# A change to a kernel

A Trainium2 kernel in Tile for eight cores. Each change is traced through the code before it is run; then its result is given, and at the end why.

## The inputs

From the reference program:

~~~python
kernel_name = 'mk_seq_preln_d1_jaxref_r8_926a77'
~~~

The reference program's inputs, by name, type and shape, before any split over the cores:

~~~text
L0_attn_hidden_states: bfloat16 [8, 512, 256]
L0_attn_wq: bfloat16 [256, 256]
L0_attn_wk: bfloat16 [256, 256]
L0_attn_wv: bfloat16 [256, 256]
L0_attn_wo: bfloat16 [256, 256]
L0_attn_rel_pos: bfloat16 [127, 8]
L0_ffn_w_gate_up: bfloat16 [2048, 256]
L0_ffn_w_proj: bfloat16 [256, 1024]
~~~

## The kernel

This version passes the check below.

~~~python
import math
import numpy as np
import ml_dtypes
import concourse.bass as bass
import concourse.tile as tile
from concourse import mybir
F32 = mybir.dt.float32
BF16 = mybir.dt.bfloat16
ALU = mybir.AluOpType
ACT = mybir.ActivationFunctionType
AX = mybir.AxisListType
S = 512
D = 256
NH = 32
HD = 8
NJ = 8
SQ8 = math.sqrt(8.0)
KAPPA = 2.4
BAND = 252
BLOCKS = [(0, 256), (256, 256)]
def input_shard_spec():
    ax = ("core_a", "core_b", "hbm")
    return {
        "L0_attn_hidden_states": (ax, None, None),
        "L0_ffn_w_gate_up": (ax, None),
        "L0_ffn_w_proj": (None, ax),
    }
def _constants():
    bf = np.zeros((128, 2176), np.float32)
    bf[:, 0:128] = np.eye(128)
    bf[:, 128:256] = np.eye(128)[::-1]
    selq = bf[:, 256:384]
    selk = bf[:, 384:512]
    for g in range(4):
        for i in range(8):
            selq[i, 32 * g + 24 + i] = 1.0
            selk[i, 32 * g + 24 + i] = 1.0
        selk[8, 32 * g + 8:32 * g + 16] = -2.0
        selk[8, 32 * g + 16:32 * g + 24] = 1.0
    q = np.arange(512)
    hi = bf[:, 512:1024]
    lo = bf[:, 1024:1536]
    kk = bf[:, 1536:2048]
    kk[8] = 1.0
    for r in range(2):
        for c in range(4):
            hi[4 * r + c] = q < c * 128 - 62
            lo[4 * r + c] = q > c * 128 + 189
            kk[4 * r + c] = (q // 128) == c
    f = np.zeros((128, 388), np.float32)
    j = np.arange(380)
    f[np.clip(252 - j, 0, 126), j] = 1.0
    f[0:4, 380] = 1.0
    f[4:8, 381] = 1.0
    f[:, 382] = np.where((np.arange(128) % 32) // 8 == 1, 0.0, -3e38)
    return bf.astype(ml_dtypes.bfloat16), f
def kernel(tc, ins, outs):
    nc = tc.nc
    x_in = ins["L0_attn_hidden_states"]
    wgu_in = ins["L0_ffn_w_gate_up"]
    wp_in = ins["L0_ffn_w_proj"]
    out = outs[0]
    cbf_np, cf_np = _constants()
    cbf_d = nc.inline_tensor(cbf_np, name="cbf")
    cf_d = nc.inline_tensor(cf_np, name="cf32")
    brow_d = nc.dram_tensor("brow_scratch", [1, 384], BF16)
    P = tc.sbuf_pool(name="persist", bufs=1)
    W = tc.sbuf_pool(name="work", bufs=2)
    EP = tc.sbuf_pool(name="epool", bufs=6)
    PS = tc.psum_pool(name="ps_s", bufs=2)
    PV = tc.psum_pool(name="ps_v", bufs=1)
    PM = tc.psum_pool(name="ps_m", bufs=3)
    with P as pp, W as wk, EP as ep, PS as ps, PV as pv, PM as pm:
        V, A, T, G = nc.vector, nc.scalar, nc.tensor, nc.gpsimd
        x = pp.tile([128, 4, D], BF16, name="x")
        nc.sync.dma_start(out=x[:], in_=x_in[:, :, :].rearrange("o (t p) d -> p (o t) d", p=128))
        cbf = pp.tile([128, 2176], BF16, name="cbf_sb")
        nc.scalar.dma_start(out=cbf[:], in_=cbf_d[:, :])
        wraw = {}
        for n, e in (("wq", nc.sync), ("wk", nc.scalar), ("wv", nc.sync), ("wo", nc.sync)):
            wraw[n] = pp.tile([128, 2, D], BF16, name="raw_" + n)
            e.dma_start(out=wraw[n][:], in_=ins["L0_attn_" + n][:, :].rearrange("(c p) d -> p c d", p=128))
        cf = pp.tile([128, 388], F32, name="cf_sb")
        nc.scalar.dma_start(out=cf[:], in_=cf_d[:, :])
        rp = pp.tile([127, HD], BF16, name="rp")
        nc.scalar.dma_start(out=rp[:], in_=ins["L0_attn_rel_pos"][:, :])
        rp9 = pp.tile([8, 2, HD], BF16, name="rp9")
        rpa = ins["L0_attn_rel_pos"][:, :]
        nc.sync.dma_start(out=rp9[:], in_=bass.AP(rpa.tensor, 0, [[0, 8], [126 * HD, 2], [1, HD]]))
        wg = pp.tile([128, 2, D], BF16, name="wg")
        nc.sync.dma_start(out=wg[:], in_=wgu_in[:, :].rearrange("(c p) d -> p c d", p=128))
        wpj = pp.tile([128, 2, 128], BF16, name="wpj")
        nc.sync.dma_start(out=wpj[:], in_=wp_in[:, :].rearrange("(c p) d -> p c d", p=128))
        ident = cbf[:, 0:128]
        selq = cbf[0:8, 256:384]
        selk = cbf[0:9, 384:512]
        mhi = cbf[0:8, 512:1024]
        mlo = cbf[0:8, 1024:1536]
        krow = cbf[0:9, 1536:2048]
        wqT = pp.tile([128, 2, NJ, 4, 32], BF16, name="wqT")
        wkT = pp.tile([128, 2, NJ, 4, 32], BF16, name="wkT")
        G.memset(wqT[:], 0.0)
        G.memset(wkT[:], 0.0)
        neghalf = pp.tile([128, 4], F32, name="neghalf")
        G.memset(neghalf[:], -0.5)
        vaug = pp.tile([128, 4, NH, 32], BF16, name="vaug")
        G.memset(vaug[:], 0.0)
        G.memset(vaug[:, :, :, 8:9], 1.0)
        ones = pp.tile([128, 1], BF16, name="ones")
        G.memset(ones[:], 1.0)
        def layernorm(src, n, dst, pre):
            st = wk.tile([128, n, 6], F32, name=pre + "st")
            mv = wk.tile([128, n, 2], F32, name=pre + "mv")
            ve = wk.tile([128, n], F32, name=pre + "ve")
            rs = wk.tile([128, n], F32, name=pre + "rs")
            for t in range(n):
                V.bn_stats(out=st[:, t, :], in_=src[:, t, :])
                V.bn_aggr(out=mv[:, t, :], in_=st[:, t, :])
            V.tensor_scalar(out=ve[:], in0=mv[:, :, 1], scalar1=1e-5, scalar2=None, op0=ALU.add)
            G.tensor_tensor(out=rs[:], in0=ve[:], in1=neghalf[:, 0:n], op=ALU.pow)
            for t in range(n):
                V.tensor_scalar(out=dst[:, t, :], in0=src[:, t, :], scalar1=mv[:, t, 0:1],
                                scalar2=rs[:, t:t + 1], op0=ALU.subtract, op1=ALU.mult)
        xn = pp.tile([128, 4, D], BF16, name="xn")
        layernorm(x, 4, xn, "a")
        def wtrans(n, dst):
            p = pm.tile([128, 2, D], BF16, name="m")
            for c in range(2):
                for o in range(2):
                    T.transpose(p[:, c, o * 128:(o + 1) * 128], wraw[n][:, o, c * 128:(c + 1) * 128], ident)
            V.tensor_copy(out=dst, in_=p[:])
        def wtrans_pad(n, dst, offs):
            p = pm.tile([128, 2, D], BF16, name="m")
            for c in range(2):
                for o in range(2):
                    T.transpose(p[:, c, o * 128:(o + 1) * 128], wraw[n][:, o, c * 128:(c + 1) * 128], ident)
            for c in range(2):
                for o in offs:
                    A.copy(out=dst[:, c, :, :, o:o + 8], in_=p[:, c, :].rearrange("p (j g d) -> p j g d", j=NJ, g=4))
        sqs = wk.tile([128, 2, D], F32, name="sqs")
        kn = pp.tile([128, 2], F32, name="kn")
        for c in range(2):
            A.activation(out=sqs[:, c, :], in_=wraw["wk"][:, c, :], func=ACT.Square, accum_out=kn[:, c:c + 1])
        half = pp.tile([128, 2], F32, name="half")
        G.memset(half[:], 0.5)
        G.tensor_tensor(out=kn[:], in0=kn[:], in1=half[:], op=ALU.pow)
        wraw["wqs"] = pp.tile([128, 2, D], BF16, name="raw_wqs")
        for c in range(2):
            V.tensor_scalar(out=wraw["wqs"][:, c, :], in0=wraw["wq"][:, c, :], scalar1=kn[:, c:c + 1], scalar2=KAPPA,
                            op0=ALU.mult, op1=ALU.mult)
        wtrans_pad("wq", wqT, (0,))
        wtrans_pad("wqs", wqT, (8, 16))
        wtrans_pad("wk", wkT, (0,))
        xnT = pp.tile([128, 2, S], BF16, name="xnT")
        xp = pm.tile([128, 2, S], BF16, name="m")
        for t in range(4):
            for c in range(2):
                T.transpose(xp[:, c, t * 128:(t + 1) * 128], xn[:, t, c * 128:(c + 1) * 128], ident)
        V.tensor_copy(out=xnT[:, 0, :], in_=xp[:, 0, :])
        A.copy(out=xnT[:, 1, :], in_=xp[:, 1, :])
        fr = pp.tile([8, 2], F32, name="fr")
        V.tensor_reduce(out=fr[:], in_=rp9[:], axis=AX.X, op=ALU.add)
        V.tensor_scalar(out=fr[:], in0=fr[:], scalar1=SQ8 / HD, scalar2=None, op0=ALU.mult)
        f0 = pp.tile([8, S], F32, name="f0")
        V.tensor_scalar(out=f0[:], in0=mlo, scalar1=fr[:, 0:1], scalar2=None, op0=ALU.mult)
        V.scalar_tensor_tensor(out=f0[:], in0=mhi, scalar=fr[:, 1:2], in1=f0[:], op0=ALU.mult, op1=ALU.add)
        fh = pp.tile([8, S], BF16, name="fh")
        V.tensor_copy(out=fh[:], in_=f0[:])
        fl = pp.tile([8, S], F32, name="fl")
        V.tensor_sub(out=fl[:], in0=f0[:], in1=fh[:])
        V.tensor_scalar(out=fl[:], in0=fl[:], scalar1=cf[0:8, 381:382], scalar2=None, op0=ALU.mult)
        qrow = pp.tile([8, S], BF16, name="qrow")
        V.scalar_tensor_tensor(out=qrow[:], in0=fh[:], scalar=cf[0:8, 380:381], in1=fl[:], op0=ALU.mult, op1=ALU.add)
        r = pp.tile([127, 1], F32, name="r")
        V.tensor_reduce(out=r[:], in_=rp[:], axis=AX.X, op=ALU.add)
        rrow = pm.tile([1, 380], F32, name="m")
        T.matmul(rrow[:], r[:], cf[0:127, 0:380], start=True, stop=True)
        erow = pp.tile([1, 384], BF16, name="erow")
        G.memset(erow[:], 0.0)
        A.activation(out=erow[:, 0:380], in_=rrow[:], func=ACT.Exp, scale=1.0 / HD)
        nc.sync.dma_start(out=brow_d[:, :], in_=erow[:])
        band = pp.tile([128, BAND], BF16, name="band")
        bandr = pp.tile([128, BAND], BF16, name="bandr")
        nc.sync.dma_start(out=bandr[:], in_=bass.AP(brow_d, 0, [[1, 128], [1, BAND]]))
        bandp = pm.tile([128, BAND], F32, name="m")
        T.matmul(bandp[:], cbf[:, 128:256], bandr[:], start=True, stop=True)
        V.tensor_copy(out=band[:], in_=bandp[:])
        qa, ka = [], []
        for j in range(NJ):
            for (lst, w, sel, row, nm) in ((ka, wkT, selk, krow, "ka"), (qa, wqT, selq, qrow[:], "qa")):
                t_ = pp.tile([128, S], BF16, name=f"{nm}{j}")
                p = pm.tile([128, S], F32, name="m")
                for c in range(2):
                    T.matmul(p[:], w[:, c, j, :, :].rearrange("p g d -> p (g d)"), xnT[:, c, :], start=(c == 0), stop=False)
                T.matmul(p[:], sel, row, start=False, stop=True)
                if nm == "qa":
                    V.tensor_scalar(out=t_[:], in0=p[:], scalar1=cf[:, 382:383], scalar2=None, op0=ALU.max)
                else:
                    V.tensor_copy(out=t_[:], in_=p[:])
                lst.append(t_)
            if j == 0:
                wvT = pp.tile([128, 2, D], BF16, name="wvT")
                wtrans("wv", wvT[:])
                for t in range(4):
                    p = pm.tile([128, D], F32, name="m")
                    for c in range(2):
                        T.matmul(p[:], xnT[:, c, t * 128:(t + 1) * 128], wvT[:, c, :], start=(c == 0), stop=(c == 1))
                    V.tensor_copy(out=vaug[:, t, :, 0:8], in_=p[:].rearrange("p (h d) -> p h d", d=8))
        woT = pp.tile([128, 2, D], BF16, name="woT")
        identf = pp.tile([128, 128], F32, name="identf")
        V.tensor_copy(out=identf[:], in_=ident)
        ctxn = pp.tile([128, 4, D], BF16, name="ctxn")
        h1 = pp.tile([128, 4, D], F32, name="h1")
        res = [pp.tile([128, q // 128, D], BF16, name=f"res{b}") for b, (_, q) in enumerate(BLOCKS)]
        wall = pp.tile([128, 8, 768], BF16, name="wall")
        def attention(q0, Q, j):
            ntt = Q // 128
            es = {}
            for gp in range(2):
                for cp in range(2):
                    sp = ps.tile([128, 2, 2, Q], F32, name="s")
                    for cc in range(2):
                        c = cp * 2 + cc
                        for gg in range(2):
                            g = gp * 2 + gg
                            T.matmul(sp[:, gg, cc, :], ka[j][32 * g:32 * g + 32, c * 128:(c + 1) * 128],
                                     qa[j][32 * g:32 * g + 32, q0:q0 + Q], start=True, stop=True,
                                     tile_position=(32 * g, 0))
                    e = ep.tile([128, 2, 2, Q], BF16, name="e")
                    A.activation(out=e[:], in_=sp[:], func=ACT.Exp, scale=1.0 / SQ8)
                    for cc in range(2):
                        c = cp * 2 + cc
                        lo, hi = max(q0, c * 128 - 62), min(q0 + Q, c * 128 + 190)
                        if lo < hi:
                            xo = lo - (c * 128 - 62)
                            V.tensor_tensor(out=e[:, :, cc, lo - q0:hi - q0], in0=e[:, :, cc, lo - q0:hi - q0],
                                            in1=band[:, None, xo:xo + hi - lo].broadcast_to([128, 2, hi - lo]), op=ALU.mult)
                    es[gp, cp] = e
            po = pv.tile([128, Q], F32, name="v")
            for c in range(4):
                for g in range(4):
                    h = 4 * j + g
                    T.matmul(po[32 * g:32 * g + 32, :], vaug[:, c, h, :], es[g // 2, c // 2][:, g % 2, c % 2, :],
                             start=(c == 0), stop=(c == 3), tile_position=(0, 32 * g))
            cu = wk.tile([128, Q], F32, name="cu")
            V.tensor_copy(out=cu[:], in_=po[:])
            pt = pm.tile([128, ntt, 4, 32], F32, name="m")
            for t in range(ntt):
                T.transpose(pt[:, t, :, :].rearrange("p g d -> p (g d)"), cu[:, t * 128:(t + 1) * 128], identf[:])
            rc = wk.tile([128, ntt, 4, 1], F32, name="rc")
            V.reciprocal(out=rc[:], in_=pt[:, :, :, 8:9])
            t0 = q0 // 128
            V.tensor_tensor(out=ctxn[:, t0:t0 + ntt, j * 32:(j + 1) * 32].rearrange("p t (g d) -> p t g d", g=4),
                            in0=pt[:, :, :, 0:8], in1=rc[:].broadcast_to([128, ntt, 4, 8]), op=ALU.mult)
        def quantize():
            pk = pp.tile([128, 768], BF16, name="pk")
            q_ = {}
            for nm, src, n in (("g", wg, 512), ("p", wpj, 256)):
                ng = n // 64
                w3 = src[:].rearrange("p c (g e) -> p (c g) e", e=64)
                sm = wk.tile([128, ng], F32, name="qsm")
                V.tensor_reduce(out=sm[:], in_=w3, axis=AX.X, op=ALU.add, apply_absolute_value=True)
                sc = wk.tile([128, ng], BF16, name="qsc")
                V.tensor_scalar(out=sc[:], in0=sm[:], scalar1=1.0 / 64, scalar2=None, op0=ALU.mult)
                V.tensor_scalar(out=sc[:], in0=sc[:], scalar1=1e-8, scalar2=None, op0=ALU.max)
                hp = wk.tile([128, ng], F32, name="qhp")
                V.tensor_scalar(out=hp[:], in0=sc[:], scalar1=0.5, scalar2=None, op0=ALU.mult)
                hn = wk.tile([128, ng], F32, name="qhn")
                V.tensor_scalar(out=hn[:], in0=sc[:], scalar1=-0.5, scalar2=None, op0=ALU.mult)
                ma = wk.tile([128, ng, 64], BF16, name="qma")
                mb = wk.tile([128, ng, 64], BF16, name="qmb")
                bc = lambda t: t[:].rearrange("p (g o) -> p g o", o=1).broadcast_to([128, ng, 64])
                V.tensor_tensor(out=ma[:], in0=w3, in1=bc(hp), op=ALU.is_gt)
                V.tensor_tensor(out=mb[:], in0=w3, in1=bc(hn), op=ALU.is_lt)
                G.tensor_tensor(out=ma[:], in0=ma[:], in1=mb[:], op=ALU.subtract)
                G.tensor_tensor(out=ma[:], in0=ma[:], in1=bc(sc), op=ALU.mult)
                G.tensor_tensor(out=mb[:], in0=ma[:], in1=w3, op=ALU.subtract)
                wq = wk.tile([128, ng, 64], BF16, name="qw" + nm)
                G.tensor_tensor(out=wq[:], in0=w3, in1=mb[:], op=ALU.add)
                q_[nm] = wq[:].rearrange("p g e -> p (g e)")
            p = pm.tile([128, 768], BF16, name="m")
            for c in range(2):
                for o in range(2):
                    T.transpose(p[:, c * 256 + o * 128:c * 256 + (o + 1) * 128],
                                q_["g"][:, o * 256 + c * 128:o * 256 + (c + 1) * 128], ident)
            for o in range(2):
                T.transpose(p[:, 512 + o * 128:512 + (o + 1) * 128], q_["p"][:, o * 128:(o + 1) * 128], ident)
            V.tensor_copy(out=pk[:], in_=p[:])
            with tc.collective(replica_groups=[list(range(8))], shared_outs=[wall[:]], sems=1) as cc:
                (recv,) = cc.sems
                inc = cc.remote_dma_broadcast_einops(wall[:], pk[:], remote_sem=recv, repeat="R p f -> S p R f")
                cc.wait_inc(recv, inc, acquire=[wall[:]])
        def post(b, q0, Q):
            ntt = Q // 128
            t0 = q0 // 128
            cT = wk.tile([128, 2, Q], BF16, name="cT")
            p = pm.tile([128, 2, Q], BF16, name="m")
            for t in range(ntt):
                for c in range(2):
                    T.transpose(p[:, c, t * 128:(t + 1) * 128], ctxn[:, t0 + t, c * 128:(c + 1) * 128], ident)
            V.tensor_copy(out=cT[:], in_=p[:])
            ao = pm.tile([128, ntt, D], F32, name="m")
            for t in range(ntt):
                for c in range(2):
                    T.matmul(ao[:, t, :], cT[:, c, t * 128:(t + 1) * 128], woT[:, c, :], start=(c == 0), stop=(c == 1))
            hh = h1[:, t0:t0 + ntt, :]
            V.tensor_tensor(out=hh, in0=ao[:], in1=x[:, t0:t0 + ntt, :], op=ALU.add)
            hn = wk.tile([128, ntt, D], BF16, name="hn")
            layernorm(hh, ntt, hn, "b")
            hnT = wk.tile([128, 2, Q], BF16, name="hnT")
            p = pm.tile([128, 2, Q], BF16, name="m")
            for t in range(ntt):
                for c in range(2):
                    T.transpose(p[:, c, t * 128:(t + 1) * 128], hn[:, t, c * 128:(c + 1) * 128], ident)
            V.tensor_copy(out=hnT[:], in_=p[:])
            hT = wk.tile([128, 8, Q], BF16, name="hT")
            hs = wk.tile([128, 8, Q], BF16, name="hs")
            for i in range(8):
                gu = pm.tile([128, 2, Q], F32, name="m")
                for u in range(2):
                    for c in range(2):
                        T.matmul(gu[:, u, :], wall[:, u * 4 + i // 2, c * 256 + (i % 2) * 128:c * 256 + (i % 2) * 128 + 128],
                                 hnT[:, c, :], start=(c == 0), stop=(c == 1))
                th = wk.tile([128, Q], F32, name="th")
                A.activation(out=th[:], in_=gu[:, 0, :], func=ACT.Tanh, scale=0.5)
                a = wk.tile([128, Q], F32, name="aa")
                V.scalar_tensor_tensor(out=a[:], in0=th[:], scalar=1.0, in1=gu[:, 0, :], op0=ALU.add, op1=ALU.mult)
                V.tensor_tensor(out=hT[:, i, :], in0=a[:], in1=gu[:, 1, :], op=ALU.mult)
                G.tensor_tensor(out=hs[:, i, :], in0=hT[:, i, :], in1=hT[:, i, :], op=ALU.mult)
            yp = pm.tile([128, ntt, D], F32, name="m")
            ss = pm.tile([128, ntt], F32, name="m")
            for t in range(ntt):
                for i in range(8):
                    T.matmul(yp[:, t, :], hT[:, i, t * 128:(t + 1) * 128], wall[:, i, 512:768], start=(i == 0), stop=(i == 7))
                for i in range(8):
                    T.matmul(ss[:, t:t + 1], hs[:, i, t * 128:(t + 1) * 128], ones[:], start=(i == 0), stop=(i == 7))
            ms = wk.tile([128, ntt], F32, name="ms")
            V.tensor_scalar(out=ms[:], in0=ss[:], scalar1=1.0 / 1024, scalar2=4 * 1.1920929e-07, op0=ALU.mult, op1=ALU.add)
            rs = wk.tile([128, ntt], F32, name="rs2")
            G.tensor_tensor(out=rs[:], in0=ms[:], in1=neghalf[:, 0:ntt], op=ALU.pow)
            for t in range(ntt):
                V.scalar_tensor_tensor(out=res[b][:, t, :], in0=yp[:, t, :], scalar=rs[:, t:t + 1], in1=hh[:, t, :],
                                       op0=ALU.mult, op1=ALU.add)
            ga = pp.tile([128, 8, ntt * D], BF16, name=f"ga{b}")
            with tc.collective(replica_groups=[list(range(8))], shared_outs=[ga[:]], sems=1) as cc:
                (recv,) = cc.sems
                inc = cc.remote_dma_broadcast_einops(ga[:], res[b][:].rearrange("p t d -> p (t d)"), remote_sem=recv, repeat="R p f -> S p R f")
                cc.wait_inc(recv, inc, acquire=[ga[:]])
            for rr in range(8):
                (nc.sync if rr % 2 else nc.scalar).dma_start(
                    out=out[rr, q0:q0 + Q, :].rearrange("(t p) d -> p t d", p=128),
                    in_=ga[:, rr, :].rearrange("p (t d) -> p t d", d=D))
        for b, (q0, Q) in enumerate(BLOCKS):
            for j in range(NJ):
                attention(q0, Q, j)
            if b == 0:
                quantize()
                wtrans("wo", woT[:])
            post(b, q0, Q)
~~~

## The check

Each version is built for the chip and then run in the instruction-level simulator with its race detector on. The run must end, and the outputs must be finite and agree with the reference within bounds. A version can fail by a data race, a semaphore race, a deadlock, NaN or inf, wrong values, a read of memory that it has not written, or a refusal by the build. The simulator fills memory that was never written with NaN and refuses most reads of bytes that still belong to an earlier tile. Tile gives a tile its slot at its first write; tiles of one tag take their slots in the order in which the code first writes them, while other ready work may be reordered; a deadlock over slots is found when the kernel is built.

## Change 1, to the kernel above

~~~diff
--- before.py
+++ after.py
@@ -9,6 +9,7 @@
 ALU = mybir.AluOpType
 ACT = mybir.ActivationFunctionType
 AX = mybir.AxisListType
+ENG = mybir.EngineType
 S = 512
 D = 256
 NH = 32
@@ -17,7 +18,8 @@
 SQ8 = math.sqrt(8.0)
 KAPPA = 2.4
 BAND = 252
-BLOCKS = [(0, 256), (256, 256)]
+BLOCKS = [(0, 256), (256, 128), (384, 128)]
+GROUP = [list(range(8))]
 def input_shard_spec():
     ax = ("core_a", "core_b", "hbm")
     return {
@@ -26,88 +28,99 @@
         "L0_ffn_w_proj": (None, ax),
     }
 def _constants():
-    bf = np.zeros((128, 2176), np.float32)
-    bf[:, 0:128] = np.eye(128)
-    bf[:, 128:256] = np.eye(128)[::-1]
-    selq = bf[:, 256:384]
-    selk = bf[:, 384:512]
+    q = np.arange(512)
+    rows = np.zeros((9, 2048), np.float32)
     for g in range(4):
         for i in range(8):
-            selq[i, 32 * g + 24 + i] = 1.0
-            selk[i, 32 * g + 24 + i] = 1.0
-        selk[8, 32 * g + 8:32 * g + 16] = -2.0
-        selk[8, 32 * g + 16:32 * g + 24] = 1.0
-    q = np.arange(512)
-    hi = bf[:, 512:1024]
-    lo = bf[:, 1024:1536]
-    kk = bf[:, 1536:2048]
-    kk[8] = 1.0
+            rows[i, 32 * g + 24 + i] = 1.0
+            rows[i, 128 + 32 * g + 24 + i] = 1.0
+        rows[8, 128 + 32 * g + 8:128 + 32 * g + 16] = -2.0
+        rows[8, 128 + 32 * g + 16:128 + 32 * g + 24] = 1.0
+    rows[8, 1280:1792] = 1.0
     for r in range(2):
         for c in range(4):
-            hi[4 * r + c] = q < c * 128 - 62
-            lo[4 * r + c] = q > c * 128 + 189
-            kk[4 * r + c] = (q // 128) == c
+            rows[4 * r + c, 256:768] = q < c * 128 - 62
+            rows[4 * r + c, 768:1280] = q > c * 128 + 189
+            rows[4 * r + c, 1280:1792] = (q // 128) == c
+    eye = np.concatenate([np.eye(128), np.eye(128)[::-1]], axis=1)
     f = np.zeros((128, 388), np.float32)
+    f[0:4, 0] = 1.0
+    f[4:8, 1] = 1.0
+    f[:, 2] = np.where((np.arange(128) % 32) // 8 == 1, 0.0, -3e38)
+    f[:, 3] = -0.5
+    f[:, 4] = 0.5
     j = np.arange(380)
-    f[np.clip(252 - j, 0, 126), j] = 1.0
-    f[0:4, 380] = 1.0
-    f[4:8, 381] = 1.0
-    f[:, 382] = np.where((np.arange(128) % 32) // 8 == 1, 0.0, -3e38)
-    return bf.astype(ml_dtypes.bfloat16), f
+    f[np.clip(252 - j, 0, 126), 8 + j] = 1.0
+    bf = ml_dtypes.bfloat16
+    return rows.astype(bf), eye.astype(bf), f
 def kernel(tc, ins, outs):
     nc = tc.nc
+    V, A, T, G = nc.vector, nc.scalar, nc.tensor, nc.gpsimd
     x_in = ins["L0_attn_hidden_states"]
-    wgu_in = ins["L0_ffn_w_gate_up"]
-    wp_in = ins["L0_ffn_w_proj"]
     out = outs[0]
-    cbf_np, cf_np = _constants()
-    cbf_d = nc.inline_tensor(cbf_np, name="cbf")
+    rows_np, eye_np, cf_np = _constants()
+    rows_d = nc.inline_tensor(rows_np, name="crows")
+    eye_d = nc.inline_tensor(eye_np, name="ceye")
     cf_d = nc.inline_tensor(cf_np, name="cf32")
     brow_d = nc.dram_tensor("brow_scratch", [1, 384], BF16)
-    P = tc.sbuf_pool(name="persist", bufs=1)
-    W = tc.sbuf_pool(name="work", bufs=2)
-    EP = tc.sbuf_pool(name="epool", bufs=6)
-    PS = tc.psum_pool(name="ps_s", bufs=2)
-    PV = tc.psum_pool(name="ps_v", bufs=1)
-    PM = tc.psum_pool(name="ps_m", bufs=3)
-    with P as pp, W as wk, EP as ep, PS as ps, PV as pv, PM as pm:
-        V, A, T, G = nc.vector, nc.scalar, nc.tensor, nc.gpsimd
+    with (
+        tc.sbuf_pool(name="persist", bufs=1) as pp,
+        tc.sbuf_pool(name="work", bufs=2) as wk,
+        tc.sbuf_pool(name="epool", bufs=12) as ep,
+        tc.psum_pool(name="ps_s", bufs=2) as ps,
+        tc.psum_pool(name="ps_v", bufs=1) as pv,
+        tc.psum_pool(name="ps_m", bufs=3) as pm,
+        tc.manual_schedule(engines={ENG.PE}),
+    ):
         x = pp.tile([128, 4, D], BF16, name="x")
-        nc.sync.dma_start(out=x[:], in_=x_in[:, :, :].rearrange("o (t p) d -> p (o t) d", p=128))
-        cbf = pp.tile([128, 2176], BF16, name="cbf_sb")
-        nc.scalar.dma_start(out=cbf[:], in_=cbf_d[:, :])
+        for h in range(2):
+            nc.sync.dma_start(out=x[:, 2 * h:2 * h + 2, :],
+                              in_=x_in[0, 256 * h:256 * h + 256, :].rearrange("(t p) d -> p t d", p=128))
         wraw = {}
-        for n, e in (("wq", nc.sync), ("wk", nc.scalar), ("wv", nc.sync), ("wo", nc.sync)):
+        def load_w(n, e):
             wraw[n] = pp.tile([128, 2, D], BF16, name="raw_" + n)
             e.dma_start(out=wraw[n][:], in_=ins["L0_attn_" + n][:, :].rearrange("(c p) d -> p c d", p=128))
+        load_w("wk", nc.scalar)
+        eye = pp.tile([128, 256], BF16, name="eye")
+        nc.scalar.dma_start(out=eye[:], in_=eye_d[:, :])
+        load_w("wq", nc.sync)
         cf = pp.tile([128, 388], F32, name="cf_sb")
-        nc.scalar.dma_start(out=cf[:], in_=cf_d[:, :])
+        nc.scalar.dma_start(out=cf[:, 0:8], in_=cf_d[:, 0:8])
         rp = pp.tile([127, HD], BF16, name="rp")
-        nc.scalar.dma_start(out=rp[:], in_=ins["L0_attn_rel_pos"][:, :])
+        nc.sync.dma_start(out=rp[:], in_=ins["L0_attn_rel_pos"][:, :])
+        rows = pp.tile([9, 2048], BF16, name="rows")
+        nc.scalar.dma_start(out=rows[:], in_=rows_d[:, :])
         rp9 = pp.tile([8, 2, HD], BF16, name="rp9")
         rpa = ins["L0_attn_rel_pos"][:, :]
         nc.sync.dma_start(out=rp9[:], in_=bass.AP(rpa.tensor, 0, [[0, 8], [126 * HD, 2], [1, HD]]))
+        nc.scalar.dma_start(out=cf[:, 8:388], in_=cf_d[:, 8:388])
+        load_w("wv", nc.sync)
+        load_w("wo", nc.sync)
         wg = pp.tile([128, 2, D], BF16, name="wg")
-        nc.sync.dma_start(out=wg[:], in_=wgu_in[:, :].rearrange("(c p) d -> p c d", p=128))
+        nc.sync.dma_start(out=wg[:], in_=ins["L0_ffn_w_gate_up"][:, :].rearrange("(c p) d -> p c d", p=128))
         wpj = pp.tile([128, 2, 128], BF16, name="wpj")
-        nc.sync.dma_start(out=wpj[:], in_=wp_in[:, :].rearrange("(c p) d -> p c d", p=128))
-        ident = cbf[:, 0:128]
-        selq = cbf[0:8, 256:384]
-        selk = cbf[0:9, 384:512]
-        mhi = cbf[0:8, 512:1024]
-        mlo = cbf[0:8, 1024:1536]
-        krow = cbf[0:9, 1536:2048]
+        nc.sync.dma_start(out=wpj[:], in_=ins["L0_ffn_w_proj"][:, :].rearrange("(c p) d -> p c d", p=128))
+        ident = eye[:, 0:128]
+        flip = eye[:, 128:256]
+        selq, selk = rows[0:8, 0:128], rows[0:9, 128:256]
+        mhi, mlo, krow = rows[0:8, 256:768], rows[0:8, 768:1280], rows[0:9, 1280:1792]
+        lim = cf[:, 2:3]
+        wz = pp.tile([128, 512], BF16, name="wz")
+        V.memset(wz[:], 0.0)
+        def warm(n):
+            for _ in range(n):
+                p = pv.tile([128, 512], F32, name="v")
+                T.matmul(p[:], wz[:, 0:128], wz[:], start=True, stop=True)
+        warm(6)
         wqT = pp.tile([128, 2, NJ, 4, 32], BF16, name="wqT")
         wkT = pp.tile([128, 2, NJ, 4, 32], BF16, name="wkT")
-        G.memset(wqT[:], 0.0)
-        G.memset(wkT[:], 0.0)
+        V.memset(wkT[:].bitcast(F32), 0.0)
+        V.memset(wqT[:].bitcast(F32), 0.0)
         neghalf = pp.tile([128, 4], F32, name="neghalf")
         G.memset(neghalf[:], -0.5)
+        half = pp.tile([128, 2], F32, name="half")
+        G.memset(half[:], 0.5)
         vaug = pp.tile([128, 4, NH, 32], BF16, name="vaug")
-        G.memset(vaug[:], 0.0)
-        G.memset(vaug[:, :, :, 8:9], 1.0)
-        ones = pp.tile([128, 1], BF16, name="ones")
-        G.memset(ones[:], 1.0)
         def layernorm(src, n, dst, pre):
             st = wk.tile([128, n, 6], F32, name=pre + "st")
             mv = wk.tile([128, n, 2], F32, name=pre + "mv")
@@ -121,43 +134,43 @@
             for t in range(n):
                 V.tensor_scalar(out=dst[:, t, :], in0=src[:, t, :], scalar1=mv[:, t, 0:1],
                                 scalar2=rs[:, t:t + 1], op0=ALU.subtract, op1=ALU.mult)
-        xn = pp.tile([128, 4, D], BF16, name="xn")
-        layernorm(x, 4, xn, "a")
-        def wtrans(n, dst):
+        def wtrans(src, dst):
             p = pm.tile([128, 2, D], BF16, name="m")
             for c in range(2):
                 for o in range(2):
-                    T.transpose(p[:, c, o * 128:(o + 1) * 128], wraw[n][:, o, c * 128:(c + 1) * 128], ident)
+                    T.transpose(p[:, c, o * 128:(o + 1) * 128], src[:, o, c * 128:(c + 1) * 128], ident)
             V.tensor_copy(out=dst, in_=p[:])
-        def wtrans_pad(n, dst, offs):
+        def wtrans_pad(src, dst, offs):
             p = pm.tile([128, 2, D], BF16, name="m")
             for c in range(2):
                 for o in range(2):
-                    T.transpose(p[:, c, o * 128:(o + 1) * 128], wraw[n][:, o, c * 128:(c + 1) * 128], ident)
-            for c in range(2):
-                for o in offs:
-                    A.copy(out=dst[:, c, :, :, o:o + 8], in_=p[:, c, :].rearrange("p (j g d) -> p j g d", j=NJ, g=4))
+                    T.transpose(p[:, c, o * 128:(o + 1) * 128], src[:, o, c * 128:(c + 1) * 128], ident)
+            for o in offs:
+                A.copy(out=dst[:, :, :, :, o:o + 8].rearrange("p c j g d -> p (c j g) d"),
+                       in_=p[:].rearrange("p c (n d) -> p (c n) d", d=8))
         sqs = wk.tile([128, 2, D], F32, name="sqs")
         kn = pp.tile([128, 2], F32, name="kn")
         for c in range(2):
             A.activation(out=sqs[:, c, :], in_=wraw["wk"][:, c, :], func=ACT.Square, accum_out=kn[:, c:c + 1])
-        half = pp.tile([128, 2], F32, name="half")
-        G.memset(half[:], 0.5)
+        xn = pp.tile([128, 4, D], BF16, name="xn")
         G.tensor_tensor(out=kn[:], in0=kn[:], in1=half[:], op=ALU.pow)
-        wraw["wqs"] = pp.tile([128, 2, D], BF16, name="raw_wqs")
+        layernorm(x[:, 0:2, :], 2, xn[:, 0:2, :], "a")
+        wqs = pp.tile([128, 2, D], BF16, name="raw_wqs")
         for c in range(2):
-            V.tensor_scalar(out=wraw["wqs"][:, c, :], in0=wraw["wq"][:, c, :], scalar1=kn[:, c:c + 1], scalar2=KAPPA,
+            V.tensor_scalar(out=wqs[:, c, :], in0=wraw["wq"][:, c, :], scalar1=kn[:, c:c + 1], scalar2=KAPPA,
                             op0=ALU.mult, op1=ALU.mult)
-        wtrans_pad("wq", wqT, (0,))
-        wtrans_pad("wqs", wqT, (8, 16))
-        wtrans_pad("wk", wkT, (0,))
+        wtrans_pad(wraw["wk"], wkT, (0,))
+        wtrans_pad(wraw["wq"], wqT, (0,))
+        warm(4)
+        wtrans_pad(wqs, wqT, (8, 16))
+        layernorm(x[:, 2:4, :], 2, xn[:, 2:4, :], "a")
         xnT = pp.tile([128, 2, S], BF16, name="xnT")
-        xp = pm.tile([128, 2, S], BF16, name="m")
-        for t in range(4):
-            for c in range(2):
-                T.transpose(xp[:, c, t * 128:(t + 1) * 128], xn[:, t, c * 128:(c + 1) * 128], ident)
-        V.tensor_copy(out=xnT[:, 0, :], in_=xp[:, 0, :])
-        A.copy(out=xnT[:, 1, :], in_=xp[:, 1, :])
+        def xtrans(h):
+            xp = pm.tile([128, 2, 256], BF16, name="m")
+            for t in range(2):
+                for c in range(2):
+                    T.transpose(xp[:, c, t * 128:(t + 1) * 128], xn[:, 2 * h + t, c * 128:(c + 1) * 128], ident)
+            V.tensor_copy(out=xnT[:, :, 256 * h:256 * h + 256], in_=xp[:])
         fr = pp.tile([8, 2], F32, name="fr")
         V.tensor_reduce(out=fr[:], in_=rp9[:], axis=AX.X, op=ALU.add)
         V.tensor_scalar(out=fr[:], in0=fr[:], scalar1=SQ8 / HD, scalar2=None, op0=ALU.mult)
@@ -168,92 +181,117 @@
         V.tensor_copy(out=fh[:], in_=f0[:])
         fl = pp.tile([8, S], F32, name="fl")
         V.tensor_sub(out=fl[:], in0=f0[:], in1=fh[:])
-        V.tensor_scalar(out=fl[:], in0=fl[:], scalar1=cf[0:8, 381:382], scalar2=None, op0=ALU.mult)
+        V.tensor_scalar(out=fl[:], in0=fl[:], scalar1=cf[0:8, 1:2], scalar2=None, op0=ALU.mult)
         qrow = pp.tile([8, S], BF16, name="qrow")
-        V.scalar_tensor_tensor(out=qrow[:], in0=fh[:], scalar=cf[0:8, 380:381], in1=fl[:], op0=ALU.mult, op1=ALU.add)
-        r = pp.tile([127, 1], F32, name="r")
-        V.tensor_reduce(out=r[:], in_=rp[:], axis=AX.X, op=ALU.add)
-        rrow = pm.tile([1, 380], F32, name="m")
-        T.matmul(rrow[:], r[:], cf[0:127, 0:380], start=True, stop=True)
-        erow = pp.tile([1, 384], BF16, name="erow")
-        G.memset(erow[:], 0.0)
-        A.activation(out=erow[:, 0:380], in_=rrow[:], func=ACT.Exp, scale=1.0 / HD)
-        nc.sync.dma_start(out=brow_d[:, :], in_=erow[:])
+        V.scalar_tensor_tensor(out=qrow[:], in0=fh[:], scalar=cf[0:8, 0:1], in1=fl[:], op0=ALU.mult, op1=ALU.add)
+        kconst = pp.tile([128, S], BF16, name="kconst")
+        qconst = pp.tile([128, S], BF16, name="qconst")
+        p = pm.tile([128, S], F32, name="m")
+        T.matmul(p[:], selk, krow, start=True, stop=True)
+        A.copy(out=kconst[:], in_=p[:])
+        xtrans(0)
+        p = pm.tile([128, S], F32, name="m")
+        T.matmul(p[:], selq, qrow[:], start=True, stop=True)
+        A.copy(out=qconst[:], in_=p[:])
+        qa = [pp.tile([128, S], BF16, name=f"qa{j}") for j in range(NJ)]
+        ka = [pp.tile([128, S], BF16, name=f"ka{j}") for j in range(NJ)]
+        def proj(j, isq, lo, n):
+            w = (wqT if isq else wkT)
+            p = pm.tile([128, n], F32, name="m")
+            for c in range(2):
+                T.matmul(p[:], w[:, c, j, :, :].rearrange("p g d -> p (g d)"), xnT[:, c, lo:lo + n],
+                         start=(c == 0), stop=(c == 1))
+            if isq:
+                V.scalar_tensor_tensor(out=qa[j][:, lo:lo + n], in0=p[:], scalar=lim, in1=qconst[:, lo:lo + n],
+                                       op0=ALU.max, op1=ALU.add)
+            else:
+                V.tensor_tensor(out=ka[j][:, lo:lo + n], in0=p[:], in1=kconst[:, lo:lo + n], op=ALU.add)
         band = pp.tile([128, BAND], BF16, name="band")
-        bandr = pp.tile([128, BAND], BF16, name="bandr")
-        nc.sync.dma_start(out=bandr[:], in_=bass.AP(brow_d, 0, [[1, 128], [1, BAND]]))
-        bandp = pm.tile([128, BAND], F32, name="m")
-        T.matmul(bandp[:], cbf[:, 128:256], bandr[:], start=True, stop=True)
-        V.tensor_copy(out=band[:], in_=bandp[:])
-        qa, ka = [], []
-        for j in range(NJ):
-            for (lst, w, sel, row, nm) in ((ka, wkT, selk, krow, "ka"), (qa, wqT, selq, qrow[:], "qa")):
-                t_ = pp.tile([128, S], BF16, name=f"{nm}{j}")
-                p = pm.tile([128, S], F32, name="m")
-                for c in range(2):
-                    T.matmul(p[:], w[:, c, j, :, :].rearrange("p g d -> p (g d)"), xnT[:, c, :], start=(c == 0), stop=False)
-                T.matmul(p[:], sel, row, start=False, stop=True)
-                if nm == "qa":
-                    V.tensor_scalar(out=t_[:], in0=p[:], scalar1=cf[:, 382:383], scalar2=None, op0=ALU.max)
-                else:
-                    V.tensor_copy(out=t_[:], in_=p[:])
-                lst.append(t_)
-            if j == 0:
-                wvT = pp.tile([128, 2, D], BF16, name="wvT")
-                wtrans("wv", wvT[:])
-                for t in range(4):
-                    p = pm.tile([128, D], F32, name="m")
-                    for c in range(2):
-                        T.matmul(p[:], xnT[:, c, t * 128:(t + 1) * 128], wvT[:, c, :], start=(c == 0), stop=(c == 1))
-                    V.tensor_copy(out=vaug[:, t, :, 0:8], in_=p[:].rearrange("p (h d) -> p h d", d=8))
+        wvT = pp.tile([128, 2, D], BF16, name="wvT")
         woT = pp.tile([128, 2, D], BF16, name="woT")
         identf = pp.tile([128, 128], F32, name="identf")
-        V.tensor_copy(out=identf[:], in_=ident)
+        ones = pp.tile([128, 1], BF16, name="ones")
         ctxn = pp.tile([128, 4, D], BF16, name="ctxn")
         h1 = pp.tile([128, 4, D], F32, name="h1")
-        res = [pp.tile([128, q // 128, D], BF16, name=f"res{b}") for b, (_, q) in enumerate(BLOCKS)]
         wall = pp.tile([128, 8, 768], BF16, name="wall")
-        def attention(q0, Q, j):
-            ntt = Q // 128
-            es = {}
-            for gp in range(2):
-                for cp in range(2):
-                    sp = ps.tile([128, 2, 2, Q], F32, name="s")
-                    for cc in range(2):
-                        c = cp * 2 + cc
-                        for gg in range(2):
-                            g = gp * 2 + gg
-                            T.matmul(sp[:, gg, cc, :], ka[j][32 * g:32 * g + 32, c * 128:(c + 1) * 128],
-                                     qa[j][32 * g:32 * g + 32, q0:q0 + Q], start=True, stop=True,
-                                     tile_position=(32 * g, 0))
-                    e = ep.tile([128, 2, 2, Q], BF16, name="e")
-                    A.activation(out=e[:], in_=sp[:], func=ACT.Exp, scale=1.0 / SQ8)
-                    for cc in range(2):
-                        c = cp * 2 + cc
-                        lo, hi = max(q0, c * 128 - 62), min(q0 + Q, c * 128 + 190)
-                        if lo < hi:
-                            xo = lo - (c * 128 - 62)
-                            V.tensor_tensor(out=e[:, :, cc, lo - q0:hi - q0], in0=e[:, :, cc, lo - q0:hi - q0],
-                                            in1=band[:, None, xo:xo + hi - lo].broadcast_to([128, 2, hi - lo]), op=ALU.mult)
-                    es[gp, cp] = e
-            po = pv.tile([128, Q], F32, name="v")
-            for c in range(4):
-                for g in range(4):
-                    h = 4 * j + g
-                    T.matmul(po[32 * g:32 * g + 32, :], vaug[:, c, h, :], es[g // 2, c // 2][:, g % 2, c % 2, :],
-                             start=(c == 0), stop=(c == 3), tile_position=(0, 32 * g))
-            cu = wk.tile([128, Q], F32, name="cu")
-            V.tensor_copy(out=cu[:], in_=po[:])
+        def band_setup():
+            r = pp.tile([127, 1], F32, name="r")
+            V.tensor_reduce(out=r[:], in_=rp[:], axis=AX.X, op=ALU.add)
+            rrow = pm.tile([1, 380], F32, name="m")
+            T.matmul(rrow[:], r[:], cf[0:127, 8:388], start=True, stop=True)
+            erow = pp.tile([1, 384], BF16, name="erow")
+            G.memset(erow[:], 0.0)
+            A.activation(out=erow[:, 0:380], in_=rrow[:], func=ACT.Exp, scale=1.0 / HD)
+            nc.sync.dma_start(out=brow_d[:, :], in_=erow[:])
+            bandr = pp.tile([128, BAND], BF16, name="bandr")
+            nc.sync.dma_start(out=bandr[:], in_=bass.AP(brow_d, 0, [[1, 128], [1, BAND]]))
+            return bandr
+        bandr = band_setup()
+        def vproj(t):
+            p = pm.tile([128, D], F32, name="m")
+            for c in range(2):
+                T.matmul(p[:], xnT[:, c, t * 128:(t + 1) * 128], wvT[:, c, :], start=(c == 0), stop=(c == 1))
+            V.tensor_copy(out=vaug[:, t, :, 0:8], in_=p[:].rearrange("p (h d) -> p h d", d=8))
+        class Grp:
+            pass
+        groups, units = [], []
+        for b, (q0, Q) in enumerate(BLOCKS):
+            for j in range(NJ):
+                g = Grp()
+                g.b, g.q0, g.Q, g.j, g.es = b, q0, Q, j, {}
+                groups.append(g)
+                nch = 512 // Q
+                for cp in range(4 // nch):
+                    for gp in range(2):
+                        units.append((g, gp, [cp * nch + k for k in range(nch)]))
+                g.last = len(units)
+        stiles = {}
+        def qk(u):
+            g, gp, cs = units[u]
+            sp = ps.tile([128, 2, len(cs), g.Q], F32, name="s")
+            for ci, c in enumerate(cs):
+                for gg in range(2):
+                    h = gp * 2 + gg
+                    T.matmul(sp[:, gg, ci, :], ka[g.j][32 * h:32 * h + 32, c * 128:(c + 1) * 128],
+                             qa[g.j][32 * h:32 * h + 32, g.q0:g.q0 + g.Q], start=True, stop=True,
+                             tile_position=(32 * h, 0))
+            stiles[u] = sp
+        def expu(u):
+            g, gp, cs = units[u]
+            e = ep.tile([128, 2, len(cs), g.Q], BF16, name="e")
+            A.activation(out=e[:], in_=stiles.pop(u)[:], func=ACT.Exp, scale=1.0 / SQ8)
+            for ci, c in enumerate(cs):
+                g.es[gp, c] = (e, ci)
+        def bandu(u):
+            g, gp, cs = units[u]
+            e = g.es[gp, cs[0]][0]
+            for ci, c in enumerate(cs):
+                lo, hi = max(g.q0, c * 128 - 62), min(g.q0 + g.Q, c * 128 + 190)
+                if lo < hi:
+                    xo = lo - (c * 128 - 62)
+                    ee = e[:, :, ci, lo - g.q0:hi - g.q0]
+                    V.tensor_tensor(out=ee, in0=ee, in1=band[:, None, xo:xo + hi - lo].broadcast_to([128, 2, hi - lo]),
+                                    op=ALU.mult)
+        def pvc(g, c):
+            if c == 0:
+                g.po = pv.tile([128, g.Q], F32, name="v")
+            for hh in range(4):
+                e, ci = g.es[hh // 2, c]
+                T.matmul(g.po[32 * hh:32 * hh + 32, :], vaug[:, c, 4 * g.j + hh, :], e[:, hh % 2, ci, :],
+                         start=(c == 0), stop=(c == 3), tile_position=(0, 32 * hh))
+            if c == 3:
+                g.cu = wk.tile([128, g.Q], F32, name="cu")
+                V.tensor_copy(out=g.cu[:], in_=g.po[:])
+        def ctx(g):
+            ntt, t0 = g.Q // 128, g.q0 // 128
             pt = pm.tile([128, ntt, 4, 32], F32, name="m")
             for t in range(ntt):
-                T.transpose(pt[:, t, :, :].rearrange("p g d -> p (g d)"), cu[:, t * 128:(t + 1) * 128], identf[:])
+                T.transpose(pt[:, t, :, :].rearrange("p g d -> p (g d)"), g.cu[:, t * 128:(t + 1) * 128], identf[:])
             rc = wk.tile([128, ntt, 4, 1], F32, name="rc")
             V.reciprocal(out=rc[:], in_=pt[:, :, :, 8:9])
-            t0 = q0 // 128
-            V.tensor_tensor(out=ctxn[:, t0:t0 + ntt, j * 32:(j + 1) * 32].rearrange("p t (g d) -> p t g d", g=4),
+            V.tensor_tensor(out=ctxn[:, t0:t0 + ntt, g.j * 32:(g.j + 1) * 32].rearrange("p t (g d) -> p t g d", g=4),
                             in0=pt[:, :, :, 0:8], in1=rc[:].broadcast_to([128, ntt, 4, 8]), op=ALU.mult)
-        def quantize():
-            pk = pp.tile([128, 768], BF16, name="pk")
+        def quant_a():
             q_ = {}
             for nm, src, n in (("g", wg, 512), ("p", wpj, 256)):
                 ng = n // 64
@@ -278,6 +316,9 @@
                 wq = wk.tile([128, ng, 64], BF16, name="qw" + nm)
                 G.tensor_tensor(out=wq[:], in0=w3, in1=mb[:], op=ALU.add)
                 q_[nm] = wq[:].rearrange("p g e -> p (g e)")
+            return q_
+        def quant_b(q_):
+            pk = pp.tile([128, 768], BF16, name="pk")
             p = pm.tile([128, 768], BF16, name="m")
             for c in range(2):
                 for o in range(2):
@@ -286,19 +327,20 @@
             for o in range(2):
                 T.transpose(p[:, 512 + o * 128:512 + (o + 1) * 128], q_["p"][:, o * 128:(o + 1) * 128], ident)
             V.tensor_copy(out=pk[:], in_=p[:])
-            with tc.collective(replica_groups=[list(range(8))], shared_outs=[wall[:]], sems=1) as cc:
+            with tc.collective(replica_groups=GROUP, shared_outs=[wall[:]], sems=1) as cc:
                 (recv,) = cc.sems
                 inc = cc.remote_dma_broadcast_einops(wall[:], pk[:], remote_sem=recv, repeat="R p f -> S p R f")
                 cc.wait_inc(recv, inc, acquire=[wall[:]])
-        def post(b, q0, Q):
-            ntt = Q // 128
-            t0 = q0 // 128
+        def post(b):
+            q0, Q = BLOCKS[b]
+            ntt, t0 = Q // 128, q0 // 128
             cT = wk.tile([128, 2, Q], BF16, name="cT")
             p = pm.tile([128, 2, Q], BF16, name="m")
             for t in range(ntt):
                 for c in range(2):
                     T.transpose(p[:, c, t * 128:(t + 1) * 128], ctxn[:, t0 + t, c * 128:(c + 1) * 128], ident)
             V.tensor_copy(out=cT[:], in_=p[:])
+            yield
             ao = pm.tile([128, ntt, D], F32, name="m")
             for t in range(ntt):
                 for c in range(2):
@@ -307,12 +349,15 @@
             V.tensor_tensor(out=hh, in0=ao[:], in1=x[:, t0:t0 + ntt, :], op=ALU.add)
             hn = wk.tile([128, ntt, D], BF16, name="hn")
             layernorm(hh, ntt, hn, "b")
+            for _ in range(3):
+                yield
             hnT = wk.tile([128, 2, Q], BF16, name="hnT")
             p = pm.tile([128, 2, Q], BF16, name="m")
             for t in range(ntt):
                 for c in range(2):
                     T.transpose(p[:, c, t * 128:(t + 1) * 128], hn[:, t, c * 128:(c + 1) * 128], ident)
             V.tensor_copy(out=hnT[:], in_=p[:])
+            yield
             hT = wk.tile([128, 8, Q], BF16, name="hT")
             hs = wk.tile([128, 8, Q], BF16, name="hs")
             for i in range(8):
@@ -327,33 +372,117 @@
                 V.scalar_tensor_tensor(out=a[:], in0=th[:], scalar=1.0, in1=gu[:, 0, :], op0=ALU.add, op1=ALU.mult)
                 V.tensor_tensor(out=hT[:, i, :], in0=a[:], in1=gu[:, 1, :], op=ALU.mult)
                 G.tensor_tensor(out=hs[:, i, :], in0=hT[:, i, :], in1=hT[:, i, :], op=ALU.mult)
+                yield
             yp = pm.tile([128, ntt, D], F32, name="m")
             ss = pm.tile([128, ntt], F32, name="m")
             for t in range(ntt):
                 for i in range(8):
                     T.matmul(yp[:, t, :], hT[:, i, t * 128:(t + 1) * 128], wall[:, i, 512:768], start=(i == 0), stop=(i == 7))
+                yield
                 for i in range(8):
                     T.matmul(ss[:, t:t + 1], hs[:, i, t * 128:(t + 1) * 128], ones[:], start=(i == 0), stop=(i == 7))
+                yield
             ms = wk.tile([128, ntt], F32, name="ms")
             V.tensor_scalar(out=ms[:], in0=ss[:], scalar1=1.0 / 1024, scalar2=4 * 1.1920929e-07, op0=ALU.mult, op1=ALU.add)
             rs = wk.tile([128, ntt], F32, name="rs2")
             G.tensor_tensor(out=rs[:], in0=ms[:], in1=neghalf[:, 0:ntt], op=ALU.pow)
-            for t in range(ntt):
-                V.scalar_tensor_tensor(out=res[b][:, t, :], in0=yp[:, t, :], scalar=rs[:, t:t + 1], in1=hh[:, t, :],
+            res = pp.tile([128, ntt * D], BF16, name=f"res{b}")
+            for t in range(ntt):
+                V.scalar_tensor_tensor(out=res[:, t * D:(t + 1) * D], in0=yp[:, t, :], scalar=rs[:, t:t + 1], in1=hh[:, t, :],
                                        op0=ALU.mult, op1=ALU.add)
             ga = pp.tile([128, 8, ntt * D], BF16, name=f"ga{b}")
-            with tc.collective(replica_groups=[list(range(8))], shared_outs=[ga[:]], sems=1) as cc:
+            with tc.collective(replica_groups=GROUP, shared_outs=[ga[:]], sems=1) as cc:
                 (recv,) = cc.sems
-                inc = cc.remote_dma_broadcast_einops(ga[:], res[b][:].rearrange("p t d -> p (t d)"), remote_sem=recv, repeat="R p f -> S p R f")
+                inc = cc.remote_dma_broadcast_einops(ga[:], res[:], remote_sem=recv, repeat="R p f -> S p R f")
                 cc.wait_inc(recv, inc, acquire=[ga[:]])
-            for rr in range(8):
-                (nc.sync if rr % 2 else nc.scalar).dma_start(
-                    out=out[rr, q0:q0 + Q, :].rearrange("(t p) d -> p t d", p=128),
-                    in_=ga[:, rr, :].rearrange("p (t d) -> p t d", d=D))
-        for b, (q0, Q) in enumerate(BLOCKS):
-            for j in range(NJ):
-                attention(q0, Q, j)
-            if b == 0:
-                quantize()
-                wtrans("wo", woT[:])
-            post(b, q0, Q)
+            for t in range(ntt):
+                nc.sync.dma_start(
+                    out=out[:, q0 + t * 128:q0 + (t + 1) * 128, :].rearrange("r p d -> p r d"),
+                    in_=ga[:, :, t * D:(t + 1) * D])
+        def early():
+            vaugf = vaug[:].rearrange("p t h d -> p (t h d)").bitcast(F32)
+            G.memset(vaugf, 0.0)
+            G.memset(vaug[:, :, :, 8:9], 1.0)
+            G.memset(ones[:], 1.0)
+            V.tensor_copy(out=identf[:], in_=ident)
+            bandp = pm.tile([128, BAND], F32, name="m")
+            T.matmul(bandp[:], flip, bandr[:], start=True, stop=True)
+            V.tensor_copy(out=band[:], in_=bandp[:])
+            wtrans(wraw["wv"], wvT[:])
+            yield
+            for t in range(4):
+                vproj(t)
+                yield
+        def qkproj():
+            for j in range(1, NJ):
+                proj(j, False, 0, 512)
+                yield
+                proj(j, True, 0, 512)
+                yield
+        def ffn_weights():
+            q_ = quant_a()
+            for _ in range(6):
+                yield
+            quant_b(q_)
+            yield
+            wtrans(wraw["wo"], woT[:])
+            yield
+        proj(0, False, 0, 256)
+        proj(0, True, 0, 256)
+        xtrans(1)
+        qk(0)
+        qk(1)
+        proj(0, False, 256, 256)
+        proj(0, True, 256, 256)
+        fill = [early(), qkproj()]
+        pend = []
+        posts = []
+        def pull(q):
+            while q:
+                try:
+                    next(q[0])
+                    return True
+                except StopIteration:
+                    q.pop(0)
+            return False
+        later = []
+        def flush():
+            while later:
+                g = later.pop(0)
+                ctx(g)
+                if g.j == NJ - 1:
+                    posts.append(post(g.b))
+        NU = len(units)
+        for u in range(NU):
+            g, gp, cs = units[u]
+            expu(u)
+            if u == 0:
+                pull(fill)
+            if g.b == 0:
+                pull(fill)
+                if g.j == 0:
+                    pull(fill)
+                    pull(fill)
+            bandu(u)
+            if g.b == 0 and g.j == 2 and u == g.last - 4:
+                fill.append(ffn_weights())
+            flush()
+            if pend:
+                pend.pop(0)()
+            if g.b > 0:
+                pull(posts)
+            if u + 2 < NU:
+                qk(u + 2)
+            if u + 1 == g.last:
+                if g.Q == 256:
+                    pend.extend([lambda g=g, c=c: pvc(g, c) for c in range(3)])
+                    pend.append(lambda g=g: (pvc(g, 3), later.append(g)))
+                else:
+                    pend.append(lambda g=g: (pvc(g, 0), pvc(g, 1)))
+                    pend.append(lambda g=g: (pvc(g, 2), pvc(g, 3), later.append(g)))
+        while pend:
+            pend.pop(0)()
+            flush()
+        flush()
+        while pull(fill) or pull(posts):
+            pass
~~~

### Trace

1. The diff in order.
 - `BLOCKS` becomes (0,256), (256,128), (384,128).
 - The constants are split into `rows` [9,2048], `eye` [128,256] and `cf` with new columns.
 - `epool` goes from 6 to 12 slots, and the tensor queue gets `tc.manual_schedule(engines={ENG.PE})`.
 - Loads are split, and `warm` matmuls are added on tag "v".
 - `wtrans_pad` merges its copies; layernorm and xn transposes are halved.
 - The `sel` matmul leaves the projections; `kconst` and `qconst` are added on VectorE instead.
 - Attention becomes `qk`, `expu`, `bandu`, `pvc`, `ctx` over `units`.
 - `quantize` is split, and `post` becomes a generator with `res` local.
 - Output DMAs are regrouped, and a driver loop interleaves everything.

2. Constants. `selk` is `rows[0:9,128:256]`, filled at `128 + 32 * g + 24 + i` and, in row 8, at 128+32g+8 (-2) and +16 (1). `krow` is columns 1280:1792; row 8 is set to 1 there, and the loop fills rows 0 to 7 only. `mhi` 256:768 and `mlo` 768:1280 match their writes. In `cf`, the old columns 380, 381 and 382 are now 0, 1 and 2, and the readers use `cf[0:8, 0:1]`, `cf[0:8, 1:2]` and `cf[:, 2:3]`. The table is at 8+j, at most 387, and the matmul reads 8:388. Both column ranges are loaded by DMA.

3. Does taking the maximum before the addition change qa? The limit is 0 only on rows 8 to 15 of each 32; `qconst` is nonzero only on rows 24 to 31, where the limit is -3e38. The order is immaterial. `kconst` holds 0, 1 and -2, and `qconst` copies bf16 `qrow` values, so rounding to bf16 loses nothing.

4. `wtrans_pad`. The destination steps for c, j and g are 1024, 128 and 32 elements, so (c j g) merges to 64 runs of step 32. The PSUM side, (c n) d with d=8, also gives 64 runs. Zeroing through F32 covers pairs of bf16 and precedes the copies. The legality of these operands holds: ScalarE may read PSUM and write SBUF.

5. PSUM size. "s" is 2·2·256·4 = 4096 B, or 2·4·128·4 = 4096 B for Q=128: two banks by two slots make four. "v" is one bank ([128,512] F32 is 2048 B). "m" is three banks; its largest tiles are 2048 B. The total is eight.

6. Can two row tiles meet in one bank? The PSUM page of the Trainium skill warns that TensorE writes from different row tiles into one bank and quadrant collide. In `sp[:, gg, ci, :]` the gg step is len(cs)·Q = 512 floats in both shapes, exactly one bank. Row tile 0 stays in bank A and row tile 1 in B; gp=1 uses the other slot. Slot reuse at `qk(u + 2)` follows the exponential that reads the tile. No shared bank.

7. Accumulation groups. `pvc` splits a group over several units: c=0 starts, c=3 ends. Only this `po` lives in the "v" bank, and each hh writes its own quadrant, so the next `start` cannot clear an unfinished group. The four hh writes go to different column tiles, which may share a bank. In `post`, yp t=0 finishes before t=1 starts, and `ss` has its own bank.

8. Writes before reads, by hand.
 - Before the loop, ka[0] and qa[0] are written 0:256, `xtrans(1)` follows, then `qk(0)` and `qk(1)` use chunks 0,1; the upper halves follow before `qk(2)`, issued at u=0.
 - u=0: four pulls run early's first part (vaug zeroed, band, wvT), then vproj 0, 1, 2; then `bandu(0)` reads a written band.
 - u=1: vproj(3), ka1, qa1. u=2: ka2, qa2, ka3, then `qk(4)` for j=1.
 - By u=9 qa7 is written; `qk(28)` comes at u=26.
 - u=4: `pvc(g,0)` of group 0 reads vaug after all four vproj.

9. FFN weights. `ffn_weights` is appended at u=8. u=9 takes qa7; u=10 runs `quant_a`; u=16 `quant_b`; u=17 wo. Group 7's pvc occupies u=32 to 35, its `ctx` is at u=36, and post(0) begins there. `wall` and `woT` are therefore written earlier in the program, and `wait_inc` with `acquire` orders the reads.

10. Can "e" slots lock? Group 8 (units 32, 33) is consumed at u=36, 37, a lag of four to five units. In issue order at most six tiles are alive, near u=7 or u=35, against 12. The exponential for u never needs a pvc issued later than its own position.

11. Can "m" slots lock with tensor order fixed? The suspicious stretch is post(0)'s tail: yp t0 at u=49, `ctx(14)`'s pt at the start of u=50, ss t0 at u=50, yp t1 at u=51, `ctx(15)`'s pt at u=52, ss t1 at u=52. Live together are yp, ss and one pt: three. The fourth tile, pt of group 15, needs the slot of group 14's pt, whose readers are a reciprocal and a multiply that depend only on that pt. Slots come from a free pool, so this one is available. A strict rotation would instead want yp's slot, and would lock; the lines do not show such a rotation. The stretch fits with no slot to spare.

12. Later stretches: post(1) starts at u=53 as post(0) ends; pt(15) was at u=52. Its gu tiles run with a pt beside them, two at a time plus slack. In the drain, the last three ctx come before post(1) reaches yp.

13. "cu" has two slots; the copy after pvc c=3 is read by `ctx` in the next trip, before the next po finishes. The `warm` tiles are written, never read, and all precede the first po; `wz` is zeroed first.

14. Outputs. `ga[:, :, t*D:(t+1)*D]` is [128,8,256], and `out[:, q0+t*128..., :]` as "r p d -> p r d" has the same shape; the rows cover 0 to 512 once. `res` is laid out t·D, as ga expects. For Q=128, ntt is 1 and every slice stays valid.

15. The band DRAM round trip keeps the same write and read of `brow_d`, and the matmul into `bandp` reads `bandr`, so Tile orders it after them. No engine that feeds it waits on later tensor work.

16. Weighing: no certain fault was found. The riskiest access is the pt of group 15 beside open yp and ss, closed by the three slots of "ps_m" and by VectorE's independent release of the earlier pt. A pass is the forecast, with slot policy as the residual risk.

Verdict before the run: it passes the check (chance of passing: 83 in 100).

### Result

The version passed the check.

## Why change 1 passed

A near version read memory that it had not written, or went out of bounds:

~~~text
concourse.bass_interp.WorkerFailure: Worker process crashed during simulation: 1 (exit code 1), 2 (exit code 1), 3 (exit code 1), 4 (exit code 1), 5 (exit code 1), 6 (exit code 1), 7 (exit code 1), 8 (exit code 1)
Worker 1 raised RuntimeError: Attempt to read data for sbuf tensor band_267 (id: 60) accessed memory that's uninitialized
(The other workers' errors are in this exception's `raised`, and on stderr.)
~~~

From that version to this one:

~~~diff
--- before.py
+++ after.py
@@ -262,4 +262,9 @@
             A.activation(out=e[:], in_=stiles.pop(u)[:], func=ACT.Exp, scale=1.0 / SQ8)
             for ci, c in enumerate(cs):
+                g.es[gp, c] = (e, ci)
+        def bandu(u):
+            g, gp, cs = units[u]
+            e = g.es[gp, cs[0]][0]
+            for ci, c in enumerate(cs):
                 lo, hi = max(g.q0, c * 128 - 62), min(g.q0 + g.Q, c * 128 + 190)
                 if lo < hi:
@@ -268,5 +273,4 @@
                     V.tensor_tensor(out=ee, in0=ee, in1=band[:, None, xo:xo + hi - lo].broadcast_to([128, 2, hi - lo]),
                                     op=ALU.mult)
-                g.es[gp, c] = (e, ci)
         def pvc(g, c):
             if c == 0:
@@ -460,4 +464,5 @@
                     pull(fill)
                     pull(fill)
+            bandu(u)
             if g.b == 0 and g.j == 2 and u == g.last - 4:
                 fill.append(ffn_weights())
~~~

The place most likely to break is the first use of `band`. It is now written inside the generator `early()`, by `V.tensor_copy(out=band[:], in_=bandp[:])`, and that code runs only when the driver first executes `pull(fill)`. Tile takes dependencies from the order in which the code issues instructions, so a reader issued before that pull has no writer to wait for.

In the near version the multiply by `band[:, None, xo:xo + hi - lo]` stood inside `expu(u)`. The driver calls `expu(u)` before `pull(fill)`, so at u=0 the multiply (q0=0, chunks 0 and 1, both overlapping the band) was issued ahead of the copy. The message names exactly this: `sbuf tensor band_267` "accessed memory that's uninitialized".

Here the multiply sits in `bandu(u)`, called after the pulls. At u=0 the first `pull(fill)` runs `early()` to its first `yield`, past the copy into `band`. The multiply then has a writer before it in program order and waits for it. `pvc` comes later still, through `pend`, so it follows `bandu` on the same `e`.

The deciding rule is write-before-read in issue order; the message and the two placements show it.

On a chip. No chip run of this version is shown, and a pass in the simulator leaves that open.

The trace in hindsight. Step 8 decided it: "then `bandu(0)` reads a written band" is the line the near version lacked.

Step 9 holds. The generator is appended at u=8; u=9 yields qa7, u=10 runs `quant_a` up to its first yield, five more yields end at u=15, and u=16 does run `quant_b`, so the number stands; "post(0) begins there" at u=36 also stands, as `flush()` precedes `pull(posts)`.

Step 11 rested on slots coming from a free pool and left open a strict rotation, "the lines do not show such a rotation"; by that step's own account a strict rotation would lock, so the pass, in which the build found no slot deadlock, speaks against it.

To carry over. When a tile's write moves into a generator that a driver loop pulls, run the driver's first trip by hand and check that the pull reaching the write is issued before the first reader.
